# A change to a kernel

A Trainium2 kernel in raw Bass. Each change is traced through the code before it is run; then its result is given, and at the end why.

## The inputs

The reference program's inputs, by name, type and shape:

~~~text
x: float32 [2, 64, 1024]
ctx_4096: float32 [2, 1024, 1024]
L0_xattn_x1_scale: float32 [1]
L0_xattn_x1_zp: float32 [1]
L0_xattn_x2_scale: float32 [1]
L0_xattn_x2_zp: float32 [1]
L0_attn_in_proj_w: float32 [18560, 1024]
L0_attn_conv_w: float32 [10240, 1, 4]
L0_attn_conv_b: float32 [10240]
L0_attn_dt_bias: float32 [128]
L0_attn_A_log: float32 [128]
L0_attn_D: float32 [128]
L0_attn_norm_w: float32 [8192]
L0_attn_out_proj_w: float32 [1024, 8192]
L0_ffn_base_W: float32 [1024, 1024]
L0_ffn_router_W: float32 [8, 1024]
L0_ffn_lora_A: float32 [8, 1024, 16]
L0_ffn_lora_B: float32 [8, 16, 1024]
L1_xattn_W_lin1: float32 [128, 512]
L1_xattn_b_lin1: float32 [128]
L1_xattn_W_lin2: float32 [128, 512]
L1_xattn_b_lin2: float32 [128]
L1_xattn_W_conv1: float32 [64, 128]
L1_xattn_W_conv2: float32 [128, 128]
L1_xattn_W_conv3: float32 [64, 256]
L1_attn_weight: float32 [1024, 1024]
L1_attn_mask: int32 [1024, 1024]
L1_ffn_w12: float32 [2048, 1024]
L1_ffn_b12: float32 [2048]
L1_ffn_w3: float32 [1024, 1024]
L1_ffn_b3: float32 [1024]
~~~

## The kernel

This version passes the check below. Parts that the changes do not touch are left out, as marked.

~~~python
from contextlib import ExitStack
import concourse.bass as bass
from concourse import mybir
F32 = mybir.dt.float32
F16 = mybir.dt.float16
BF16 = mybir.dt.bfloat16
I32 = mybir.dt.int32
ALU = mybir.AluOpType
ACT = mybir.ActivationFunctionType
AX = mybir.AxisListType.X
P = 128
B, L, D = 2, 64, 1024
T = B * L
KC = D // P
HALF = 512
# ... lines 16 to 20 left out
NH, HD, NG, NS, CK = 128, 64, 8, 128, 4
# ... lines 22 to 27 left out
N = 1024
C = 64
NM = 4
WIN = 10
NHEAD = 4
CH = C // NHEAD
NT = N // P
BITS = 10
def fcopy(ap, dims, offset=0):
    return bass.AP(tensor=ap.tensor, offset=ap.offset + offset, ap=[list(ap.ap[0])] + [list(d) for d in dims])
class Kit:
# ... lines 39 to 42 left out
    def sem(self, name):
        return self.ctx.enter_context(self.nc.semaphore(name))
# ... lines 45 to 54 left out
def norm_vector(nc, v, k, n):
# ... lines 56 to 60 left out
    for i in range(2):
        cols = slice(i * HALF, (i + 1) * HALF)
        nc.vector.tensor_scalar(k.h[:, cols], k.x[:, cols], k.mv[:, 0:1], k.rstd[:, 0:1], ALU.subtract, ALU.mult).then_inc(n.stat, 1)
# ... lines 64 to 78 left out
def norm_copy_scalar(nc, act, k, n, banks=(0, 1)):
    act.wait_ge(n.turned, n.turns(1))
    nc.scalar.copy(k.hT[:, 0:4, :], k.ps[:, banks[0], :].rearrange("p (c t) -> p c t", t=P)).then_inc(n.copied, 1)
# ... lines 82 to 84 left out
def stage_quantised_product(nc, k, dr):
    CHUNKS, BUFS, KPC = 8, 8, 2
    with ExitStack() as ctx:
# ... lines 88 to 94 left out
        sc = k.sb("scales", [P, 4], F32, ctx)
# ... lines 96 to 101 left out
        s_x, s_sc, s_co = k.sem("q_x_in"), k.sem("q_scales_in"), k.sem("q_coords_in")
# ... lines 103 to 113 left out
        def _(sp):
            sp.dma_start(k.x[:, :], dr["x"]).then_inc(s_x, 16)
            for i, name in enumerate(("L0_xattn_x1_scale", "L0_xattn_x1_zp", "L0_xattn_x2_scale", "L0_xattn_x2_zp")):
                sp.dma_start(sc[:, i:i + 1], dr[name].partition_broadcast(P)).then_inc(s_sc, 16)
# ... lines 118 to 133 left out
        def _(pool):
            nc.gpsimd.memset(k.ident[:, :], 0.0).then_inc(s_const0, 1)
# ... lines 136 to 148 left out
        def _(v):
# ... lines 150 to 153 left out
            v.wait_ge(s_sc, 64)
            nc.vector.reciprocal(rec[:, 0:1], sc[:, 0:1]).then_inc(s_prm, 1)
            nc.vector.reciprocal(rec[:, 1:2], sc[:, 2:3]).then_inc(s_prm, 1)
            for i in range(2):
                nc.vector.tensor_scalar(off[:, i:i + 1], sc[:, 2 * i + 1:2 * i + 2], -1.0, QMID, ALU.mult, ALU.add).then_inc(s_prm, 1)
            nc.vector.tensor_tensor(s12[:, :], sc[:, 0:1], sc[:, 2:3], ALU.mult).then_inc(s_prm, 1)
            v.wait_ge(n.stat, n.stats(6))
            v.wait_ge(s_prm, 5)
            nc.vector.tensor_scalar(q1f, k.h[:, :], rec[:, 0:1], sc[:, 1:2], ALU.mult, ALU.add).then_inc(s_q1, 1)
# ... lines 163 to 165 left out
            nc.vector.tensor_scalar(q1[:, :], q1f, ROUND, ROUND + QMID, ALU.add, ALU.subtract).then_inc(s_q1, 1)
# ... lines 167 to 177 left out
            nc.vector.tensor_copy(k.coord[:, :], k.ps[:, 7, 0:B * 3 * NT]).then_inc(k.coord_ready, 1)
            for c in range(CHUNKS):
# ... lines 180 to 184 left out
                nc.vector.tensor_scalar(q2[:, b, kc:kc + KPC, :], buf, ROUND, ROUND + QMID, ALU.add, ALU.subtract).then_inc(s_q2, 1)
            v.wait_ge(s_mm, 1)
            v.wait_ge(s_q1, 9)
            for h in range(2):
                cols = slice(h * HALF, (h + 1) * HALF)
# ... lines 190 to 192 left out
            for h in range(2):
                cols = slice(h * HALF, (h + 1) * HALF)
# ... lines 195 to 201 left out
        def _(act):
# ... lines 203 to 206 left out
            for c in range(CHUNKS):
                if c == 2:
# ... lines 209 to 211 left out
                    for b in range(B):
                        nc.scalar.copy(q1z[:, b, :, b * L:(b + 1) * L], turned[:, :, b * L:(b + 1) * L]).then_inc(s_q1z, 1)
                buf = cbuf[c % BUFS]
                act.wait_ge(s_ctx[c % BUFS], 16 * (c // BUFS + 1))
                nc.scalar.activation(buf, buf, ACT.Identity, bias=sc[:, 3:4], scale=rec[:, 1:2]).then_inc(s_aff, 1)
        @block.tensor
        def _(pe):
            pe.wait_ge(s_const, 3)
            pe.wait_ge(s_co, 32)
            nc.tensor.transpose(k.ps[:, 7, 0:B * 3 * NT], crow[:, :], k.ident[0:B * 3 * NT, 0:B * 3 * NT]).then_inc(s_ct, 1)
# ... lines 222 to 242 left out
class SortKeys:
# ... lines 244 to 249 left out
    def link(self, ins):
        self.done += 1
        ins.then_inc(self.s_key, 1)
# ... lines 253 to 273 left out
        for var, order in enumerate(((0, 1, 2), (1, 0, 2))):
# ... lines 275 to 277 left out
    def transform(self, bits):
        vec, link = self.nc.vector, self.link
        X = [self.flat(1, i) for i in range(3)]
# ... lines 281 to 292 left out
    def finish(self):
        vec, w, link = self.nc.vector, self.w, self.link
        X = [self.flat(1, i) for i in range(3)]
# ... lines 296 to 317 left out
        vec.transpose(w.rows[:, :], self.k.keys[:, :]).then_inc(self.s_key, 1)
# ... lines 319 to 321 left out
def stage_mixer(nc, k, dr):
    TP = L + CK - 1
    NPAR = CK + 3
    G0 = 5
    with ExitStack() as ctx:
# ... lines 327 to 355 left out
        w.rows = sb("w_rows", [P, NM * B * NT])
        sem = lambda name: k.sem(f"m_{name}")
# ... lines 358 to 373 left out
        ps = k.ps
# ... lines 375 to 378 left out
        def _(sp):
# ... lines 380 to 382 left out
            def load_xg(g, q, first):
# ... lines 384 to 388 left out
                src = dr["w_in"][bass.ds(blk, 4)] if not first else dr["w_in"][blk:blk + 4]
                sp.dma_start(chunk(q), src.rearrange("j p c -> p j c")).then_inc(k.ring_in[q], 16)
            def load_out(g, h, first):
# ... lines 392 to 397 left out
                src = dr["w_out"][blk:blk + 4] if first else dr["w_out"][bass.ds(blk, 4)]
                sp.dma_start(chunk(4 + h), src.rearrange("j p c -> p j c")).then_inc(k.ring_in[4 + h], 16)
# ... lines 400 to 419 left out
            sp.dma_start(k.ring[:, 0:KC, :], dr["base_w"]).then_inc(k.moe_in, 16)
            sp.dma_start(k.ring[:, 8:10, :].rearrange("p a c -> p (a c)")[:, 0:KC * (ER + NE)], dr["lora_a_router"]).then_inc(k.moe_in, 16)
            sp.dma_start(k.ring[:, 10, :], dr["lora_b"]).then_inc(k.moe_in, 16)
        @block.tensor
        def _(pe):
            norm_tensor(nc, pe, k, n)
            pe.wait_ge(n.copied, n.copies)
            def project(weights, q, blocks):
                bank = q % 2
# ... lines 429 to 442 left out
            nc.tensor.transpose(ps[:, 2, P:2 * P], dta[:, :], k.ident[:, :]).then_inc(s_dtt, 1)
# ... lines 444 to 467 left out
            def group(g, first, final=False):
# ... lines 469 to 501 left out
                for h in range(GH):
                    for b in range(B):
                        rows = slice(b * L, (b + 1) * L)
# ... lines 505 to 518 left out
        def _(act):
# ... lines 520 to 528 left out
            def pad(bank, half):
                for b in range(B):
                    ins = nc.scalar.copy(xpad[:, 4 * half:4 * half + 4, b, CK - 1:TP],
                                         ps[:, bank, :].rearrange("p (j t) -> p j t", t=T)[:, :, b * L:(b + 1) * L])
                ins.then_inc(s_evac, 1)
# ... lines 534 to 554 left out
            def group(g, first, final=False):
# ... lines 556 to 574 left out
                for h in range(2):
# ... lines 576 to 578 left out
                    for j in range(4 * h, 4 * h + 4):
                        ins = nc.scalar.mul((xc if final else yn)[:, j, :], y[:, j, :], parg[:, j, CK + 2:CK + 3])
                    ins.then_inc(s_yn, 1)
# ... lines 582 to 589 left out
        def _(v):
# ... lines 591 to 619 left out
            def convolve(half, params, c):
                for i in range(CK):
# ... lines 622 to 624 left out
                    for j in range(4):
                        src, dst = xpad[:, 4 * half + j, :, tap:tap + L], xc[:, 4 * half + j, :].rearrange("p (b l) -> p b l", b=B)
                        if i == 0:
                            ins = vec.tensor_scalar(dst, src, params(j, tap), params(j, CK), ALU.mult, ALU.add)
                        else:
                            ins = vec.scalar_tensor_tensor(out=dst, in0=src, scalar=params(j, tap), in1=dst, op0=ALU.mult, op1=ALU.add)
                        ins.then_inc(s_cv, 1)
# ... lines 632 to 643 left out
            def rank(g):
                vec.tensor_copy(kcol[:, :], k.keys[:, bass.ds(g * NT, NT)]).then_inc(s_rk, 1)
# ... lines 646 to 659 left out
                vec.tensor_reduce(k.rank[:, bass.ds(g * NT, NT)], racc[:, :, :], AX, ALU.add).then_inc(s_rk, 1)
# ... lines 661 to 666 left out
            def after_out(g, bank=6):
# ... lines 668 to 671 left out
                for c in range(2):
                    cols = slice(c * HALF, (c + 1) * HALF)
                    vec.scalar_tensor_tensor(out=k.x[:, cols], in0=ps[:, bank + c, :], scalar=grs[:, 0:1], in1=k.x[:, cols],
                                             op0=ALU.mult, op1=ALU.add).then_inc(s_xup, 1)
            def group(g, first, final=False):
                if not first:
                    v.wait_ge(s_yn, 2 * g)
                vec.tensor_copy(parg[:, :, :].rearrange("p j c -> p (j c)"), par[:, bass.ds(g, 1), :].rearrange("p a c -> p (a c)")).then_inc(s_pg, 1)
# ... lines 680 to 693 left out
                vec.tensor_tensor(MT[:, :, :], decay[:, :, :], fcopy(gm[:, bass.ds(g, 1), :], [[0, GH], [1, L]]), ALU.mult).then_inc(s_M, 1)
# ... lines 695 to 698 left out
                for h in range(2):
                    v.wait_ge(s_xT, 2 * g + h + 1)
                    vec.tensor_tensor(xs[:, h * HALF:(h + 1) * HALF].rearrange("p (a d) -> p a d", d=HD),
                                      ps[:, 2 + h, :].rearrange("p (a d) -> p a d", d=HD),
                                      fcopy(dt_tok[:, bass.ds(g * GH + 8 * h, 8)], [[1, 8], [0, HD]]), ALU.mult).then_inc(s_xs, 1)
# ... lines 704 to 729 left out
        def _(pool):
            gp = nc.gpsimd
            gp.memset(tri_le[:, :], 1.0).then_inc(s_const0, 1)
            gp.memset(tri_gt[:, :], 0.0).then_inc(s_const0, 1)
            gp.memset(tri_s[:, :], 1.0).then_inc(s_const0, 1)
            gp.memset(ones[:, :], 1.0).then_inc(s_const, 1)
            gp.memset(xpad[:, :, :, :], 0.0).then_inc(s_const, 1)
# ... lines 737 to 740 left out
            for b in range(B):
                rows, cols = slice(b * L, (b + 1) * L), slice(b * L, (b + 1) * L)
# ... lines 743 to 745 left out
                gp.memset(tri_gt[rows, cols], 1.0).then_inc(s_const, 1)
# ... lines 747 to 750 left out
            def scaled_steps(g, first):
# ... lines 752 to 755 left out
                gp.tensor_tensor(seg_rhs[:, :, :], fcopy(adt_tok[:, bass.ds(g * GH, GH)], [[1, GH], [0, L]]),
                                 fcopy(tri_le[:, :], [[0, GH], [1, L]]), ALU.mult).then_inc(s_rhs, 1)
            def load_keys(g, first):
# ... lines 759 to 762 left out
                pool.dma_start(krow[:, :], bass.AP(tensor=row.tensor, offset=row.offset, ap=[[0, P], [1, N]])).then_inc(s_krow, 16)
                pool.dma_start(mchunk[:, :], dr["mask_t"][bass.ds(g * P, P), :]).then_inc(s_mch, 16)
            def gated(g, first):
                for h in range(2):
# ... lines 767 to 770 left out
                    gp.tensor_tensor(half(y), half(z), half(sgate), ALU.mult).then_inc(s_y, 1)
                pool.wait_ge(s_ysq, g + 1)
                for i, n in enumerate((4, 2, 1)):
# ... lines 774 to 776 left out
                    gp.tensor_tensor(flat(0), flat(0), flat(n), ALU.add).then_inc(s_sq, 1)
            pool.wait_ge(s_ext, 2)
            gp.partition_all_reduce(w.allmax[:, :], w.ext[:, :], P, bass.bass_isa.ReduceOp.max).then_inc(s_allmax, 1)
# ... lines 780 to 785 left out
            for q in range(4):
                pool.dma_start(bass.AP(tensor=keyd.tensor, offset=keyd.offset + q * row, ap=[[P, row], [row * P, 2], [1, row]]),
                               w.rows[q * row:(q + 1) * row, :].rearrange("c (a p) -> c a p", a=2)).then_inc(s_kd, 16)
# ... lines 789 to 799 left out
def stage_lora_experts(nc, k, dr):
    SCALING = 2.0
    with ExitStack() as ctx:
        sb = lambda name, shape, dt=F32: k.sb(name, shape, dt, ctx)
        prob, nmax, esum, ersum = sb("prob", [P, NE]), sb("nmax", [P, 1]), sb("esum", [P, 1]), sb("ersum", [P, 1])
        gt, eq, before = sb("gt", [P, NE, NE]), sb("eq", [P, NE, NE]), sb("before", [P, NE, NE])
        place, wsel = sb("place", [P, NE]), sb("wsel", [P, NE])
        mid, midT = sb("mid", [P, ER]), sb("midT", [P, T])
        sem = lambda name: k.sem(f"e_{name}")
# ... lines 809 to 811 left out
        ps = k.ps
# ... lines 813 to 818 left out
        def _(pe):
# ... lines 820 to 831 left out
            nc.tensor.transpose(ps[:, 5, 0:P], mid[:, :], k.ident[:, :]).then_inc(s_mt, 1)
            pe.wait_ge(s_mc, 1)
            for c in range(2):
                nc.tensor.matmul(ps[:, 3 + c, :], midT[:, :], k.ring[:, 10, c * HALF:(c + 1) * HALF], start=False, stop=True).then_inc(s_out, 1)
            hold_clock(nc, k, 7, 2 * HOLD)
        @block.scalar
        def _(act):
# ... lines 839 to 843 left out
            nc.scalar.copy(midT[:, :], ps[:, 5, 0:P]).then_inc(s_mc, 1)
            load_root(nc, k)
        @block.vector
        def _(v):
# ... lines 848 to 851 left out
            def link(ins):
                done[0] += 1
                ins.then_inc(s_r, 1)
# ... lines 855 to 877 left out
            vec.tensor_tensor(mid[:, :].rearrange("p (e r) -> p e r", e=NE), ps[:, 2, 0:ER].rearrange("p (e r) -> p e r", e=NE),
                              fcopy(wsel[:, :], [[1, NE], [0, RANK]]), ALU.mult).then_inc(s_r, 1)
            one_hots(range(4, PERMS))
            for c in range(2):
                cols = slice(c * HALF, (c + 1) * HALF)
                v.wait_ge(s_out, c + 1)
                vec.tensor_tensor(k.x[:, cols], ps[:, 3 + c, :], k.x[:, cols], ALU.add).then_inc(s_x, 1)
# ... lines 885 to 892 left out
def stage_sparse_linear_and_ffn(nc, k, dr, out):
    MB = D // P
    with ExitStack() as ctx:
# ... lines 896 to 900 left out
        sem = lambda name: k.sem(f"f_{name}")
# ... lines 902 to 905 left out
        ps = k.ps
        block = ctx.enter_context(nc.Block())
        @block.sync
        def _(sp):
# ... lines 910 to 916 left out
            for c in range(2):
                sp.wait_ge(s_fin, c + 1)
                sp.dma_start(out.rearrange("b l d -> (b l) d")[:, c * HALF:(c + 1) * HALF], k.x[:, c * HALF:(c + 1) * HALF]).then_inc(s_store, 16)
# ... lines 920 to 969 left out
        def _(v):
            norm_vector(nc, v, k, n5)
            norm_copy_vector(nc, v, k, n5)
            for c in range(2):
                cols = slice(c * HALF, (c + 1) * HALF)
                v.wait_ge(s_sp, c + 1)
                nc.vector.tensor_tensor(k.x[:, cols], ps[:, 2 + c, :], k.x[:, cols], ALU.add).then_inc(s_x, 1)
# ... lines 977 to 986 left out
            for c in range(2):
                cols = slice(c * HALF, (c + 1) * HALF)
                v.wait_ge(s_out, c + 1)
                nc.vector.tensor_tensor(k.x[:, cols], ps[:, 6 + c, :], k.x[:, cols], ALU.add).then_inc(s_fin, 1)
STEP, TRIO = 24, 3
STEPS = -(-N // STEP)
LEAD = WIN // 2
ROWS = TRIO * WIN
COLS = STEP * WIN
LASTN = N - LEAD - (STEPS - 1) * STEP + LEAD
REG = LASTN - LEAD
# ... lines 998 to 1000 left out
PERMS = 10
PRODUCTS = NM * B * NT
PHASES = 4
FIRST = 2 * PHASES
LAST = 3
TURN_LAG, PV_LAG, LINEAR_LAG, REDUCE_LAG = 2, 4, 5, 6
SCALE = 256.0
# ... lines 1008 to 1014 stand in the diff
def perm_buffer(layer, j):
    return (j if layer == 1 else PRODUCTS - 1 - j) % PERMS
class CloudConstants:
    def __init__(self, k):
        self.iota = k.sb("iota", [P, N], F16)
        self.X = [k.sb(f"X{u}", [P, 4, STEP // TRIO * 32], F16) for u in range(2)]
# ... lines 1021 to 1023 left out
        self.f16 = k.sb("f16", [P, N + STEP], F16)
        self.WC = [k.sb("WC1", [P, 3, P], BF16), k.sb("WC2", [P, 2, P], BF16)]
        self.lin_n, self.lin_c = k.sb("lin_n", [P, 2, 2, P], F32), k.sb("lin_c", [P, 2, NM, P], F32)
        self.conv, self.blin = k.sb("conv_t", [P, 2, P], F32), k.sb("b_lin", [P, 2, 1], F32)
        self.filled, self.shaped = k.sem("c_filled"), k.sem("c_shaped")
def cloud_constants(nc, pool, k, c):
    gp = nc.gpsimd
    for whole in (c.X[0], c.X[1], c.PP[0], c.PP[1], c.conv_d, c.blocks, c.f16, c.WC[0], c.WC[1]):
        gp.memset(whole[(slice(None),) * len(whole.shape)], 0.0).then_inc(c.filled, 1)
    gp.memset(c.rows_u[:, :], 1.0).then_inc(c.filled, 1)
    gp.memset(c.cols_v[:, :, :], -FAR).then_inc(c.filled, 1)
    gp.iota(c.iota[:, :], [[1, N]], base=0, channel_multiplier=0, allow_small_or_imprecise_dtypes=True).then_inc(c.filled, 1)
    pool.wait_ge(c.filled, 12)
    for q in range(4):
        gp.memset(c.blocks[32 * q:32 * q + 32, 32 * q:32 * q + 32], 1.0).then_inc(c.filled, 1)
    pool.wait_ge(c.filled, 16)
    made = 0
    for r in range(2):
        half = slice(r * C, (r + 1) * C)
        for m, cnt, value in ((c.rows_u[half, :].rearrange("p (s i) -> p s i", i=32), 4, 1.0), (c.cols_v[half, :, :], SLOTS, FAR)):
            gp.affine_select(out=m, in_=m, compare_op=ALU.is_ge, fill=0.0, base=0, pattern=[[0, cnt], [1, m.shape[2]]],
                             channel_multiplier=-WIN).then_inc(c.shaped, 1)
            pool.wait_ge(c.shaped, made + 1)
            gp.affine_select(out=m, in_=m, compare_op=ALU.is_ge, fill=0.0, base=WIN - 1, pattern=[[0, cnt], [-1, m.shape[2]]],
                             channel_multiplier=WIN).then_inc(c.shaped, 1)
            pool.wait_ge(c.shaped, made + 2)
            gp.affine_select(out=m, in_=m, compare_op=ALU.is_ge, fill=value, base=30, pattern=[[0, cnt], [0, m.shape[2]]],
                             channel_multiplier=-1).then_inc(c.shaped, 1)
            pool.wait_ge(c.shaped, made + 3)
            gp.affine_select(out=m, in_=m, compare_op=ALU.is_ge, fill=0.0, base=31, pattern=[[0, cnt], [0, m.shape[2]]],
# ... lines 1054 to 1056 left out
class Cloud:
    def __init__(self, k, ctx):
        sb = lambda name, shape, dt=F32: k.sb(name, shape, dt, ctx)
        made = k.cloud
        self.iota, self.X, self.PP, self.rows_u, self.cols_v = made.iota, made.X, made.PP, made.rows_u, made.cols_v
        self.conv_d, self.blocks, self.f16, self.WC = made.conv_d, made.blocks, made.f16, made.WC
        slots = lambda first, count: k.ring[:, first:first + count, :].rearrange("p a n -> p (a n)")
        self.perm = k.perm
# ... lines 1065 to 1070 stand in the diff
        self.fTr = k.ring[:, 0:4, :]
        self.S = [sb(f"S{u}", [P, 2 * SLOTS, ROWS]) for u in range(2)]
        self.mx = [sb(f"mx{u}", [P, 2 * SLOTS]) for u in range(2)]
        self.den = [sb(f"den{u}", [P, 2 * SLOTS]) for u in range(2)]
        self.PT = [sb(f"PT{u}", [P, 4, 2 * SLOTS, 32, 2], F16) for u in range(2)]
        self.PC = [sb(f"P_turned{u}", [P, 2 * SLOTS, 32, 2], F16) for u in range(2)]
        self.XR = [x.rearrange("p (s d) -> p s d", s=SLOTS) for x in (slots(7 + u // 2, 1).bitcast(F16)[:, u % 2 * N:(u % 2 + 1) * N] for u in range(PHASES))]
        self.OT = [sb(f"OT{u}", [P, 2, B, COLS]) for u in range(2)]
        self.step_sems = [k.sem(f"c_{i}") for i in ("X", "scores", "max", "shifted", "exp", "den", "P", "P_high", "P_low", "P_turned",
# ... lines 1080 to 1087 stand in the diff
        self.conv_2, self.flag = sb("conv3_last", [P, C]), sb("block_flags", [P, KC * 32])
        self.conv3_in = k.sem("conv3_in")
        self.WN = sb("WN", [P, 2, B, P])
        self.wparts, self.wrest = sb("WC_parts", [P, 3, P], BF16), sb("WC_rest", [P, P])
def stage_cloud_layer(nc, k, dr, c, layer):
    O = C * layer
    nb = 1 if layer == 1 else B
    with ExitStack() as ctx:
        sem = lambda name: k.sem(f"c{layer}_{name}")
# ... lines 1097 to 1109 stand in the diff
        def placed(it, ph):
            before = (layer - 1) * (STEPS - STEPS // 2 if ph % 2 == 0 else STEPS // 2)
            return it * 32 + 64 * before + (64 if ph % 2 == 0 else 32)
        s_end, s_std = sem("end"), sem("std")
        if layer == 1:
# ... lines 1115 to 1119 left out
        turns = n.turns if n else lambda count: count
        WC = c.WC[layer - 1]
        src = k.h if layer == 1 else c.f1
        ps = k.ps
        xt = [ps[:, bank, :].bitcast(F16) for bank in XT_BANK]
        block = ctx.enter_context(nc.Block())
        def walk(eng, body):
            for it in range(FIRST):
                body(it, lambda lag, it=it: (it - lag, (it - lag) % PHASES))
            with eng.Fori(FIRST // PHASES, (STEPS - LAST) // PHASES) as four:
# ... lines 1130 to 1135 left out
        after = lambda it, lag: not isinstance(it, int) or it >= lag
        @block.sync
        def _(sp):
            if layer == 1:
                for u in range(2):
                    sp.dma_start(c.PT[u][:, :, :, :, :].rearrange("p q s i w -> p q (s i w)"), fcopy(c.X[u][:, 0, :], [[0, 4], [1, N]])).then_inc(s_zero, 16)
            if layer == 1:
                sp.dma_start(c.conv_2[:, :], dr["conv3_last"]).then_inc(c.conv3_in, 16)
                for b in range(B):
                    rows = slice(b * C, (b + 1) * C)
# ... lines 1146 to 1162 stand in the diff
                u = ph % 2
                sp.wait_ge(s_turned, t0 + it + 1)
                if draining(it):
                    sp.wait_ge(s_PV, t0 + it - 1)
                for q in range(4):
                    quad = slice(32 * q, 32 * q + 32)
# ... lines 1169 to 1171 left out
        def _(pe):
            hold_clock(nc, k, 5, HOLD)
            def weight_products():
# ... lines 1175 to 1178 left out
                for m in range(NM):
                    nc.tensor.matmul(ps[:, 6, 2 * O:3 * O], lin_c[:, m, :], conv[:, 0:O], start=m == 0, stop=m == NM - 1)
                nc.tensor.matmul(ps[:, 6, 3 * P:3 * P + 1], conv[:, :], blin[:, :], start=True, stop=True).then_inc(s_wp, 1)
# ... lines 1182 to 1184 left out
            if layer == 1:
                norm_tensor(nc, pe, k, n)
            else:
                for i in halves:
                    for j in range(4):
# ... lines 1190 to 1220 stand in the diff
            else:
                pe.wait_ge(s_both, 16 * 2 * B)
            def scores(it, ph):
                if not inside(it):
                    return
                pe.wait_ge(s_X, t0 + it + 1)
                if after(it, 1):
                    pe.wait_ge(s_sub, t0 + it)
                X = c.X[ph % 2]
                for r in range(2):
                    half = slice(r * C, (r + 1) * C)
                    nc.tensor.matmul(ps[:, S_BANK + r, 0:COLS], c.rows_u[half, :], c.cols_v[half, :, :].rearrange("p s i -> p (s i)"),
                                     start=True, stop=False)
                for slot in range(SLOTS):
                    ab, G = slot // 2, slot % 2
                    for q in range(4):
                        at = (G * 4 + q) * 32
                        for r in range(2):
                            half = slice(r * C, (r + 1) * C)
                            mm = nc.tensor.matmul(ps[32 * q:32 * q + 32, S_BANK + r, slot * ROWS:(slot + 1) * ROWS], X[half, ab, at:at + 32],
                                                  X[half, ab, at:at + ROWS], start=False, stop=slot == SLOTS - 1)
                mm.then_inc(s_S, 1)
            def rows(it, ph):
                if not inside(it):
# ... lines 1245 to 1252 stand in the diff
                mm.then_inc(s_xt, 1)
            def weighted_rows(it, ph):
                if not inside(it):
                    return
                pe.wait_ge(s_PT[ph % 2], placed(it, ph))
# ... lines 1258 to 1261 left out
                for slot in range(SLOTS):
                    at = slot % 4 * 4 * ROWS
                    for part in range(2):
                        for r in range(2):
                            half = slice(r * C, (r + 1) * C)
                            mm = nc.tensor.matmul(ps[half, O_BANK + slot // 4, at:at + 4 * ROWS], XR[:, slot, half], PT[:, :, r * SLOTS + slot, 0:ROWS, part],
                                                  start=part == 0, stop=part == 1)
                mm.then_inc(s_PV, 1)
            def linear(it, ph):
# ... lines 1271 to 1276 left out
                if layer == 1:
                    centre = fcopy(c.f16[:, bass.ds(it * STEP + LEAD, STEP)], [[1, STEP], [0, WIN]])
                else:
                    centre = fcopy(c.both[:, 0, bass.ds(it * STEP + LEAD, STEP)], [[N + STEP, B], [1, STEP], [0, WIN]])
# ... lines 1281 to 1290 left out
            def step(it, lagged):
                scores(*lagged(0))
                rows(*lagged(0))
# ... lines 1294 to 1298 left out
            if layer == 2:
                pe.wait_ge(c.conv3_in, 16 * (1 + B))
                pe.wait_ge(s_sub, t0 + STEPS)
                for half in range(2):
                    cols = slice(half * HALF, (half + 1) * HALF)
                    nc.tensor.matmul(ps[:, half, :], c.conv_d[:, 0, :], k.h[:, cols], start=True, stop=False)
                    mm = nc.tensor.matmul(ps[:, half, :], c.conv_d[:, 1, :], c.f1[:, cols], start=False, stop=False)
# ... lines 1306 to 1309 left out
        def _(act):
            sc = nc.scalar
            if layer == 1:
                norm_scalar(nc, act, k, n)
            for made, half in enumerate(halves):
                act.wait_ge(s_turn, turns(made + 1))
                sc.mul(c.spl[:, 0, 4 * half:4 * half + 4, :], ps[:, half, :].rearrange("p (c t) -> p c t", t=P), SCALE).then_inc(s_spl, 1)
            if n:
# ... lines 1318 to 1334 stand in the diff
                act.wait_ge(s_PV, t0 + it + 1)
                if after(it, 2):
                    act.wait_ge(s_H, t0 + it - 1)
                sc.copy(c.OT[ph % 2][:, :, :, :].rearrange("p a b n -> p a (b n)"), ps[:, O_BANK:O_BANK + 2, 0:2 * COLS]).then_inc(s_O, 1)
            def copy_rows(it, ph):
# ... lines 1340 to 1342 left out
                sc.copy(c.XR[ph][:, :, :].rearrange("p s d -> p (s d)"), xt[ph % 2]).then_inc(s_XR, 1)
            def high_part(it, ph):
# ... lines 1345 to 1349 left out
                sc.copy(c.PP[ph % 2][:, :, 0:ROWS, 0], c.S[ph % 2][:, :, :]).then_inc(s_hi, 1)
            def exponentials(it, ph):
# ... lines 1352 to 1355 left out
                sc.activation(S, S, ACT.Exp, scale=float((NM * CH) ** -0.5)).then_inc(s_E, 1)
# ... lines 1357 to 1362 left out
            for b in range(nb):
                act.wait_ge(s_end, nb)
                sc.activation(c.stdb[:, b:b + 1], c.mvb[:, b, 1:2], ACT.Sqrt, bias=k.eps[:, 0:1]).then_inc(s_std, 1)
        @block.vector
        def _(v):
# ... lines 1368 to 1370 left out
            def second_part(at, whole, first, made):
                v.wait_ge(s_spl, spl0 + made)
                vec.scalar_tensor_tensor(out=at, in0=whole, scalar=SCALE, in1=first, op0=ALU.mult, op1=ALU.subtract).then_inc(s_wc, 1)
            def weights():
                v.wait_ge(s_wp, wp0 + 1)
                for b in range(B):
                    at = b * C if layer == 1 else 0
                    vec.tensor_copy(c.WN[:, :, b, at:at + O], ps[:, 6, 0:2 * O].rearrange("p (a o) -> p a o", a=2)).then_inc(s_wc, 1)
                vec.tensor_copy(c.cb[:, :], ps[:, 6, 3 * P:3 * P + 1]).then_inc(s_wc, 1)
                rest = ps[:, 6, 2 * O:3 * O]
                for s in range(3):
                    if s:
                        v.wait_ge(s_wc, wc0 + 2 + B + 2 * s)
                        vec.tensor_tensor(c.wrest[:, 0:O], rest, c.wparts[:, s - 1, 0:O], ALU.subtract).then_inc(s_wc, 1)
                        rest = c.wrest[:, 0:O]
                        v.wait_ge(s_wc, wc0 + 3 + B + 2 * s)
                    vec.tensor_copy(c.wparts[:, s, 0:O], rest).then_inc(s_wc, 1)
                v.wait_ge(s_wc, wc0 + 2 + B + 1 + 5)
                for b in range(B):
                    rows = slice(b * C, (b + 1) * C)
                    if layer == 1:
                        vec.tensor_copy(WC[rows, :, b * C:(b + 1) * C], c.wparts[rows, :, 0:O]).then_inc(s_wc, 1)
                    else:
                        vec.tensor_copy(WC[rows, 0:2 - b, :], c.wparts[rows, b:3:2, 0:O]).then_inc(s_wc, 1)
            for made, half in enumerate(halves):
# ... lines 1396 to 1402 stand in the diff
                    weights()
                if layer == 1 and j == 4 * NT:
# ... lines 1405 to 1411 stand in the diff
                for i in range(LEAD):
                    vec.tensor_copy(c.pre[:, :, i, 0:i + LEAD + 1], c.fsT[:, :, 0:i + LEAD + 1]).then_inc(s_fs, 1)
                    if i < LEAD - 1:
                        vec.tensor_copy(c.pre[:, :, i, i + LEAD + 1:WIN], ends(i + LEAD, [[0, WIN - i - LEAD - 1]])).then_inc(s_fs, 1)
            def reduce(it, ph):
# ... lines 1417 to 1420 left out
                cols = LASTN * WIN if last else COLS
                raw = c.f1[:, None, :] if layer == 1 else c.f2[:, :, :]
                H = ps[:, H_BANK + ph % 2, 0:nb * COLS].rearrange("p (b n) -> p b n", b=nb)
                for b in range(nb):
                    st = c.stats[:, b, it, :] if isinstance(it, int) else c.stats[:, b, bass.ds(it, 1), :].rearrange("p a s -> p (a s)")
                    vec.bn_stats(st, H[:, b, 0:cols])
                win = H.rearrange("p b (n j) -> p b n j", j=WIN)
                if last:
                    vec.tensor_reduce(raw[:, :, N - REG:N], win[:, :, 0:REG, :], AX, ALU.max)
                    ins = vec.tensor_reduce(raw[:, :, 0:LEAD], win[:, :, REG:LASTN, :], AX, ALU.max)
                else:
                    ins = vec.tensor_reduce(raw[:, :, bass.ds(it * STEP + LEAD, STEP)], win, AX, ALU.max)
                ins.then_inc(s_red, 1)
            def shift(it, ph):
# ... lines 1435 to 1444 left out
                vec.tensor_tensor(S[:, :, :].rearrange("p (r s) i -> p r s i", r=2), scores,
                                  fcopy(c.mx[u][:, :], [[SLOTS, 2], [1, SLOTS], [0, ROWS]]), ALU.subtract).then_inc(s_sub, 1)
# ... lines 1447 to 1476 left out
            vec.tensor_scalar(c.shift[:, 0:nb], c.mvb[:, 0:nb, 0], c.cb[:, 0:1], c.cb[:, 0:1], ALU.add, ALU.subtract).then_inc(s_end, 1)
# ... lines 1478 to 1481 left out
            for b in range(nb):
                vec.tensor_scalar(raws[b], raws[b], c.shift[:, b:b + 1], c.rsb[:, b:b + 1], ALU.subtract, ALU.mult).then_inc(s_end, 1)
            for b in range(nb):
                v.wait_ge(s_end, nb + 3 + b)
                vec.scalar_tensor_tensor(out=raws[b], in0=raws[b], scalar=0.2, in1=raws[b], op0=ALU.mult, op1=ALU.max).then_inc(s_end, 1)
            v.wait_ge(s_end, 3 * nb + 2)
        @block.gpsimd
        def _(pool):
# ... lines 1490 to 1504 stand in the diff
                u = ph % 2
                if after(it, 2):
                    pool.wait_ge(s_xt, t0 + it - 1)
                start, point, trio = [[c.W, 4], [1, WIN]], [[N, 4], [0, WIN]], lambda dims, cnt, step: [dims[0], [TRIO * step, cnt], [step, TRIO], dims[1]]
# ... lines 1509 to 1515 stand in the diff
                ins = gp.tensor_tensor(fcopy(c.X[u][:, 0, 0:1], full(cnt)),
                                       fcopy(c.fsT[:, 0, bass.ds(it * STEP, 1)], trio(start, cnt, 1)),
                                       fcopy(c.fTr[:, 0, bass.ds(it * STEP + LEAD, 1)], trio(point, cnt, 1)), ALU.subtract)
                if last:
                    gp.memset(c.X[u][:, :, LASTN // TRIO * 32 + LASTN % TRIO * WIN:], 0.0)
                    for i in range(cnt * TRIO, LASTN):
                        at = i // TRIO * 32 + i % TRIO * WIN
                        n0 = it * STEP + LEAD + i if i < REG else i - REG
                        near = c.fsT[:, :, n0 - LEAD:n0 - LEAD + WIN] if i < REG else c.pre[:, :, n0, :]
                        ins = gp.tensor_tensor(c.X[u][:, :, at:at + WIN], near, fcopy(c.fTr[:, 0, n0:n0 + 1], [[N, 4], [0, WIN]]), ALU.subtract)
                ins.then_inc(s_X, 1)
            def normalise(it, ph):
# ... lines 1528 to 1531 left out
                gp.tensor_tensor(S, S, fcopy(c.den[ph % 2][:, :], [[1, 2 * SLOTS], [0, ROWS]]), ALU.mult).then_inc(s_P, 1)
            def low_part(it, ph):
                if not inside(it):
                    return
                PP = c.PP[ph % 2]
                pool.wait_ge(s_hi, t0 + it + 1)
                gp.tensor_tensor(PP[:, :, 0:ROWS, 1], c.S[ph % 2][:, :, :], PP[:, :, 0:ROWS, 0], ALU.subtract).then_inc(s_lo, 1)
            def step(it, lagged):
# ... lines 1540 to 1546 stand in the diff
                pool.wait_ge(k.wt_in, 16)
                w = k.wt[:, :, :].rearrange("p k (n j) -> p (k n) j", j=32)
                gp.tensor_tensor(w, w, fcopy(c.flag[:, :], [[1, KC * 32], [0, 32]]), ALU.mult)
def stage_cloud_output(nc, k, dr, c):
    with ExitStack() as ctx:
        sb = lambda name, shape, dt=F32: k.sb(name, shape, dt, ctx)
        res = c.fsg[:, 0:NT // 2, :].rearrange("p t d -> p (t d)")
        stats, mv, std, rs = sb("o_stats", [P, 2, 6]), sb("o_mv", [P, 2]), sb("o_std", [P, 1]), sb("o_rs", [P, 1])
        sem = lambda name: k.sem(f"o_{name}")
        s_h, s_st, s_std, s_x = (sem(i) for i in ("h", "stat", "std", "x"))
        ps = k.ps
        block = ctx.enter_context(nc.Block())
        @block.tensor
        def _(pe):
            for half in range(2):
                cols = slice(half * HALF, (half + 1) * HALF)
                for b in range(B):
                    mm = nc.tensor.matmul(ps[b * C:(b + 1) * C, half, :], c.conv_2[:, :], c.f2[:, b, cols], start=False, stop=True)
# ... lines 1565 to 1567 left out
        def _(act):
            act.wait_ge(s_st, 3)
            nc.scalar.activation(std[:, :], mv[:, 1:2], ACT.Sqrt, bias=k.eps[:, 0:1]).then_inc(s_std, 1)
        @block.vector
        def _(v):
            vec = nc.vector
            for half in range(2):
                v.wait_ge(s_h, half + 1)
                vec.bn_stats(stats[:, half, :], ps[:, half, :]).then_inc(s_st, 1)
            v.wait_ge(s_st, 2)
            vec.bn_aggr(mv[:, :], stats[:, :, :]).then_inc(s_st, 1)
            v.wait_ge(s_std, 1)
            vec.reciprocal(rs[:, :], std[:, :]).then_inc(s_st, 1)
            v.wait_ge(s_st, 4)
            for half in range(2):
                cols = slice(half * HALF, (half + 1) * HALF)
                vec.tensor_scalar(res[:, cols], ps[:, half, :], mv[:, 0:1], rs[:, 0:1], ALU.subtract, ALU.mult).then_inc(s_st, 1)
            v.wait_ge(s_st, 6)
            vec.scalar_tensor_tensor(out=res[:, :], in0=res[:, :], scalar=0.2, in1=res[:, :], op0=ALU.mult, op1=ALU.max).then_inc(s_st, 1)
            v.wait_ge(s_st, 7)
            for half in range(2):
                cols = slice(half * HALF, (half + 1) * HALF)
                vec.tensor_tensor(k.x[:, cols], res[:, cols], k.x[:, cols], ALU.add).then_inc(s_x, 1)
# ... lines 1591 to 1599 left out
def host_layout(inp, np):
# ... lines 1601 to 1624 left out
    for layer, perm in ((1, (2, 0, 3, 1)), (2, (1, 3, 0, 2))):
# ... lines 1626 to 1632 left out
    d["conv3_diag"] = w[:2 * C].reshape(2, C, C).transpose(1, 0, 2)
    d["conv3_last"] = w[2 * C:]
    return {n: np.ascontiguousarray(v) for n, v in d.items()}
def build(nc, dr, out):
    with ExitStack() as ctx:
# ... lines 1638 to 1641 left out
        k.ident = k.sb("ident", [P, P], F32)
# ... lines 1643 to 1650 left out
        k.coord = k.sb("coord", [P, B * 3 * NT], F32)
        k.keys = k.sb("keys", [P, NM * B * NT], F32)
        k.rank = k.sb("rank", [P, NM * B * NT], F32)
        k.msum = k.sb("msum", [P, KC * 32], F32)
        k.ring_in = [k.sem(f"ring_in{i}") for i in range(6)]
        k.norm_stat, k.norm_std, k.norm_turned, k.norm_copied = (k.sem(f"norm_{i}") for i in ("stat", "std", "turned", "copied"))
        k.moe_in = k.sem("moe_in")
# ... lines 1658 to 1663 stand in the diff
        stage_quantised_product(nc, k, dr)
        stage_mixer(nc, k, dr)
        stage_lora_experts(nc, k, dr)
        stage_point_cloud(nc, k, dr)
        stage_sparse_linear_and_ffn(nc, k, dr, out)
def kernel(**inputs):
# ... lines 1670 to 1674 left out
    dr = {n: nc.dram_tensor(f"in_{n}", a.shape, mybir.dt.from_np(a.dtype), kind="ExternalInput").ap() for n, a in arrays.items()}
    out = nc.dram_tensor("out_0", (B, L, D), F32, kind="ExternalOutput").ap()
# ... lines 1677 to 1679 left out
~~~

## The check

Each version is built for the chip and then run in the instruction-level simulator with its race detector on. The run must end, and the outputs must be finite and agree with the reference within bounds. A version can fail by a data race, a semaphore race, a deadlock, NaN or inf, wrong values, a read of memory that it has not written, or a refusal by the build. The simulator fills memory that was never written with NaN and refuses most reads of bytes that still belong to an earlier tile.

## Change 1, to the kernel above

~~~diff
--- before.py
+++ after.py
@@ -1008,7 +1008,7 @@
 PARTS_AND_WEIGHTS = 2 + B + 1 + 5 + B
 def sort_order(layer, j):
     j = j if layer == 1 else PRODUCTS - 1 - j
-    return j // (NM * NT), j // NT % NM, j % NT
+    return j % B, j // (B * NT), j // B % NT
 def rank_column(layer, j):
     b, m, t = sort_order(layer, j)
     return (m * B + b) * NT + t
@@ -1065,6 +1065,7 @@
         self.spl = slots(9, 1).bitcast(F16).rearrange("p (s t c) -> p s t c", s=2, t=NT)
         self.both = sb("f16_both", [P, B, N + STEP], F16)
         self.fsg = slots(7, 2).rearrange("p (t d) -> p t d", t=NT)
+        self.sorted = [k.ring[:, 7 + u, :] for u in range(2)]
         self.W = N + WIN - 1 - LEAD
         self.fsT = sb("sortedT", [P, 4, self.W])
         self.pre = sb("first_windows", [P, 4, LEAD, WIN])
@@ -1080,8 +1081,9 @@
                                                     "X_turned", "X_rows", "PV", "O", "H", "reduced")]
         self.placed = [k.sem(f"c_P_placed{u}") for u in range(2)]
         self.order_sems = [k.sem(f"c_{i}") for i in ("split", "f16", "weight_products", "parts_and_weights", "centre_copied", "perm",
-                                                     "ordered", "rows", "sorted_turned", "sorted_copied", "windows")]
+                                                     "ordered", "sorted_rows", "placed_sorted", "placed_head", "placed_tail", "windows")]
         self.stats = sb("stats", [P, B, STEPS, 6])
+        self.rows_kept, self.kept = k.rows_kept, k.sem("c_rows_kept")
         self.mvb, self.stdb, self.rsb, self.shift, self.cb = sb("mvb", [P, B, 2]), sb("stdb", [P, B]), sb("rsb", [P, B]), sb("shift", [P, B]), sb("cb", [P, 1])
         self.f1, self.f2 = k.ring[:, 4, :], k.ring[:, 5:7, :]
         self.lin_n, self.lin_c, self.conv, self.blin = made.lin_n, made.lin_c, made.conv, made.blin
@@ -1097,13 +1099,15 @@
         if layer == 1:
             s_zero = sem("placed_zeros")
         s_turn = k.norm_turned if layer == 1 else sem("turned")
-        s_spl, s_f16, s_wp, s_wc, s_cc, s_perm, s_ord, s_row, s_st, s_sc, s_fs = c.order_sems
-        spl0, f160, wp0, wc0, cc0, perm0, ord0, row0, st0, sc0, fs0 = ((layer - 1) * i for i in (
-            2, 2, 1, PARTS_AND_WEIGHTS, 16 * B * NHEAD * NM, PRODUCTS - PERMS, PRODUCTS, B * NM, 8, 8, 2 * LEAD))
-        order = [sort_order(layer, j)[:2] for j in range(0, PRODUCTS, NT)]
+        s_spl, s_f16, s_wp, s_wc, s_cc, s_perm, s_ord, s_row, s_sc, s_head, s_tail, s_fs = c.order_sems
+        spl0, f160, wp0, wc0, cc0, perm0, ord0, row0, sc0, head0, tail0, fs0 = ((layer - 1) * i for i in (
+            2, 2, 1, PARTS_AND_WEIGHTS, 16 * B * NHEAD, PRODUCTS - PERMS, NM * NT, 2 * NM, 16 * 8 * (NM - 1), 16 * 8, 16 * 8, 2 * LEAD))
+        methods = [sort_order(layer, j)[1] for j in range(0, PRODUCTS, B * NT)]
         halves = (0, 1) if layer == 1 else (1, 0)
-        batches = (order[0][0], order[-1][0])
-        turned_order = [(half, a) for half in range(2) for a in range(2)]
+        heads = [(b, a, r) for b in range(B) for a in range(2) for r in range(2)]
+        def place_sorted(eng, i, b, a, r, cols):
+            at, to = b * C + (a * 2 + r) * CH, r * C + methods[i] * CH
+            return eng.dma_start(c.fsT[to:to + CH, a * B + b, cols], c.sorted[i % 2][at:at + CH, cols])
         (s_X, s_S, s_max, s_sub, s_E, s_den, s_P, s_hi, s_lo, s_turned, s_xt, s_XR, s_PV, s_O, s_H, s_red) = c.step_sems
         t0 = STEPS * (layer - 1)
         s_PT = c.placed
@@ -1146,17 +1150,29 @@
                     sp.dma_start(c.conv_d[rows, :, rows], dr["conv3_diag"]).then_inc(c.conv3_in, 16)
             if layer == 1:
                 sp.wait_ge(n.stat, n.stats(6))
+            sp.dma_start(c.rows_kept, src[:, :]).then_inc(c.kept, 16)
+            sp.wait_ge(c.kept, 16 * layer)
             for a in range(2):
                 for b in range(B):
                     for r in range(2):
-                        for m in range(NM):
-                            at, to = b * C + (a * 2 + r) * CH, r * C + m * CH
-                            sp.dma_start(c.fTr[to:to + CH, a * B + b, :], src[at:at + CH, :]).then_inc(s_cc, 16)
+                        at = b * C + (a * 2 + r) * CH
+                        sp.dma_start(c.fTr[r * C:(r + 1) * C, a * B + b, :].rearrange("(m c) n -> m c n", m=NM),
+                                     bass.AP(tensor=c.rows_kept.tensor, offset=c.rows_kept.offset + at * N, ap=[[0, NM], [N, CH], [1, N]])).then_inc(s_cc, 16)
             if layer == 2:
                 sp.wait_ge(s_f16, f160 + 2)
                 for to in range(2):
                     for b in range(B):
                         sp.dma_start(c.both[to * C:(to + 1) * C, b, :], c.f16[b * C:(b + 1) * C, :]).then_inc(s_both, 16)
+            for i in range(NM - 1):
+                sp.wait_ge(s_row, row0 + 2 * (i + 1))
+                for b, a, r in heads:
+                    place_sorted(sp, i, b, a, r, slice(0, N)).then_inc(s_sc, 16)
+            sp.wait_ge(s_row, row0 + 2 * NM - 1)
+            for b, a, r in heads[:4]:
+                place_sorted(sp, NM - 1, b, a, r, slice(0, HALF)).then_inc(s_head, 16)
+            sp.wait_ge(s_row, row0 + 2 * NM)
+            for b, a, r in heads:
+                place_sorted(sp, NM - 1, b, a, r, slice(HALF, N)).then_inc(s_tail, 16)
             def place(it, ph):
                 if not inside(it):
                     return
@@ -1190,31 +1206,28 @@
                         mm = nc.tensor.transpose(ps[:, i, j * P:(j + 1) * P], src[:, (4 * i + j) * P:(4 * i + j + 1) * P], k.ident[:, :])
                     mm.then_inc(s_turn, 1)
             hold_clock(nc, k, 5, 2 * HOLD)
-            for i, (b, m) in enumerate(order):
+            for i in range(NM):
+                bank = 2 * ((i + 1) % 2)
                 if i >= 2:
-                    pe.wait_ge(s_row, row0 + i - 1)
+                    pe.wait_ge(s_row, row0 + 2 * (i - 1))
                 for at in range(NT):
-                    j = i * NT + at
+                    j = (i * NT + at) * B
                     t = sort_order(layer, j)[2]
                     if i == 0 and at in (0, NT // 2):
                         pe.wait_ge(s_wc, wc0 + (1 if at == 0 else 2))
+                    if i == 1 and at == 0:
+                        pe.wait_ge(s_wc, wc0 + 2)
                     if j >= PERMS:
-                        pe.wait_ge(s_perm, perm0 + j - PERMS + 1)
-                    for pt in range(NT):
+                        pe.wait_ge(s_perm, perm0 + j - PERMS + B)
+                    for half in range(2):
                         for s in range(2):
-                            mm = nc.tensor.matmul(ps[:, (i + halves[0]) % 2, pt * C:(pt + 1) * C], c.perm[:, perm_buffer(layer, j), pt * P:(pt + 1) * P],
-                                                  c.spl[:, s, t, b * C:(b + 1) * C], start=at + pt + s == 0,
-                                                  stop=at == NT - 1 and pt == NT - 1 and s == 1)
+                            for x in range(B):
+                                b = sort_order(layer, j + x)[0]
+                                mm = nc.tensor.matmul(ps[b * C:(b + 1) * C, bank + half, :], c.spl[:, s, t, b * C:(b + 1) * C],
+                                                      c.perm[:, perm_buffer(layer, j + x), half * HALF:(half + 1) * HALF],
+                                                      start=at + s == 0, stop=at == NT - 1 and s == 1)
                     mm.then_inc(s_ord, 1)
-                if i % NM == NM - 1:
-                    pe.wait_ge(s_row, row0 + i + 1)
-                    for n_turned, (half, a) in enumerate(turned_order):
-                        g = i // NM * 4 + n_turned
-                        if g >= 2:
-                            pe.wait_ge(s_sc, sc0 + g - 1)
-                        for j in range(4):
-                            mm = nc.tensor.transpose(ps[:, 2 + g % 2, j * P:(j + 1) * P], c.fsg[:, 4 * half + j, a * P:(a + 1) * P], k.ident[:, :])
-                        mm.then_inc(s_st, 1)
+            pe.wait_ge(s_row, row0 + 2 * NM)
             pe.wait_ge(s_wc, wc0 + PARTS_AND_WEIGHTS)
             if layer == 1:
                 pe.wait_ge(s_f16, f160 + 2)
@@ -1245,8 +1258,6 @@
                     return
                 if after(it, 2):
                     pe.wait_ge(s_XR, t0 + it - 1)
-                elif it == 0:
-                    pe.wait_ge(s_sc, sc0 + 8)
                 for slot in range(SLOTS):
                     ab, G = slot // 2, slot % 2
                     mm = nc.tensor.transpose(xt[ph % 2][:, slot * P:(slot + 1) * P], c.X[ph % 2][:, ab, G * P:(G + 1) * P], k.identh[:, :])
@@ -1318,17 +1329,17 @@
                 act.wait_ge(n.stat, n.stats(6))
             sc.copy(c.f16[:, 0:N], src[:, :]).then_inc(s_f16, 1)
             sc.copy(c.f16[:, N:N + LEAD], src[:, 0:LEAD]).then_inc(s_f16, 1)
-            for i, (b, m) in enumerate(order):
+            for i in range(NM):
+                bank = 2 * ((i + 1) % 2)
                 act.wait_ge(s_ord, ord0 + NT * (i + 1))
-                if i == NM:
-                    act.wait_ge(s_st, st0 + 4)
-                sc.mul(fcopy(c.fsg[:, :, m * CH:], [[2 * P, NT], [C, NHEAD], [1, CH]]),
-                       ps[:, (i + halves[0]) % 2, :].rearrange("p (t h c) -> p t h c", t=NT, h=NHEAD), 1 / SCALE).then_inc(s_row, 1)
-                if i % NM == NM - 1:
-                    for n_turned, (half, a) in enumerate(turned_order):
-                        g = i // NM * 4 + n_turned
-                        act.wait_ge(s_st, st0 + g + 1)
-                        sc.copy(c.fsT[:, a * B + b, half * HALF:(half + 1) * HALF], ps[:, 2 + g % 2, :]).then_inc(s_sc, 1)
+                if i >= 2:
+                    act.wait_ge(s_sc, sc0 + 16 * 8 * (i - 1))
+                for half in range(2):
+                    sc.mul(c.sorted[i % 2][:, half * HALF:(half + 1) * HALF], ps[:, bank + half, :], 1 / SCALE).then_inc(s_row, 1)
+                    if i == NM - 1 and half == 0:
+                        act.wait_ge(s_row, row0 + 2 * NM - 1)
+                        for b, a, r in heads[4:]:
+                            place_sorted(act, i, b, a, r, slice(0, HALF)).then_inc(s_head, 16)
             def unload(it, ph):
                 if not inside(it):
                     return
@@ -1396,7 +1407,7 @@
                 second_part(c.spl[:, 1, 4 * half:4 * half + 4, :], ps[:, half, :].rearrange("p (c t) -> p c t", t=P),
                             c.spl[:, 0, 4 * half:4 * half + 4, :], made + 1)
             for j in range(PERMS, PRODUCTS):
-                v.wait_ge(s_ord, ord0 + j - PERMS + 1)
+                v.wait_ge(s_ord, ord0 + (j - PERMS) // B + 1)
                 at = rank_column(layer, j)
                 vec.tensor_scalar(c.perm[:, perm_buffer(layer, j), :], c.iota[:, :], k.rank[:, at:at + 1], None, ALU.is_equal).then_inc(s_perm, 1)
                 if j == 3 * NT:
@@ -1405,7 +1416,9 @@
                     v.wait_ge(s_sum, 1)
                     vec.tensor_scalar(c.flag[:, :], ps[:, 7, 0:KC * 32], 0.0, None, ALU.is_gt)
             def edges():
-                v.wait_ge(s_sc, sc0 + 8)
+                v.wait_ge(s_sc, layer * 16 * 8 * (NM - 1))
+                v.wait_ge(s_head, head0 + 16 * 8)
+                v.wait_ge(s_tail, tail0 + 16 * 8)
                 row = c.W
                 ends = lambda at, dims: fcopy(c.fsT[:, 0, at:], [[row, 4]] + dims)
                 vec.tensor_copy(c.fsT[:, :, N:row], ends(N - 1, [[0, row - N]])).then_inc(s_fs, 1)
@@ -1490,15 +1503,9 @@
             gp = nc.gpsimd
             if layer == 1:
                 pool.wait_ge(s_zero, 32)
-            pool.wait_ge(s_cc, cc0 + 16 * B * NHEAD * NM)
-            def first_differences():
-                for landed, a, count, b in ((4, 0, 2, batches[0]), (5, 0, 1, batches[1]), (6, 1, 1, batches[1])):
-                    pool.wait_ge(s_sc, sc0 + landed)
-                    ab = a * B + b
-                    ins = gp.tensor_tensor(fcopy(c.X[0][:, ab, :], [[B * STEP // TRIO * 32, count], [32, STEP // TRIO], [WIN, TRIO], [1, WIN]]),
-                                           fcopy(c.fsT[:, ab, :], [[B * c.W, count], [TRIO, STEP // TRIO], [1, TRIO], [1, WIN]]),
-                                           fcopy(c.fTr[:, ab, LEAD:], [[B * N, count], [TRIO, STEP // TRIO], [1, TRIO], [0, WIN]]), ALU.subtract)
-                ins.then_inc(s_X, 1)
+            pool.wait_ge(s_cc, cc0 + 16 * B * NHEAD)
+            pool.wait_ge(s_sc, sc0 + 16 * 8 * (NM - 1))
+            pool.wait_ge(s_head, head0 + 16 * 8)
             def differences(it, ph):
                 if not inside(it):
                     return
@@ -1509,7 +1516,7 @@
                 full = lambda cnt: [[STEP // TRIO * 32, 4], [32, cnt], [WIN, TRIO], [1, WIN]]
                 last = isinstance(it, int) and it == STEPS - 1
                 if isinstance(it, int) and it == 2:
-                    pool.wait_ge(s_sc, sc0 + 8)
+                    pool.wait_ge(s_tail, tail0 + 16 * 8)
                 if last:
                     pool.wait_ge(s_fs, fs0 + 2 * LEAD)
                 cnt = REG // TRIO if last else STEP // TRIO
@@ -1540,7 +1547,7 @@
                 normalise(*lagged(0))
                 differences(*lagged(-2))
                 low_part(*lagged(0))
-            first_differences()
+            differences(0, 0)
             differences(1, 1)
             walk(pool, step)
             if layer == 2:
@@ -1658,6 +1665,7 @@
         k.coord_ready = k.sem("coord_ready")
         k.ps = ctx.enter_context(nc.psum_tensor("ps", [P, 8, HALF], F32))
         k.lin_in, k.wt_in, k.w3_in = k.sem("lin_in"), k.sem("wt_in"), k.sem("w3_in")
+        k.rows_kept = nc.dram_tensor("cloud_rows", [P, N], F32).ap()
         k.cloud = CloudConstants(k)
         k.ring, k.wt = k.sb("ring", [P, 16, D], F32), k.sb("wt", [P, KC, D], F32)
         k.perm = k.ring[:, 16 - PERMS // 2:16, :].rearrange("p a n -> p (a n)").bitcast(F16).rearrange("p (u n) -> p u n", n=N)
~~~

### Trace

1. The hunks, in order.
- `sort_order`: j now maps to b = j % 2, m = j // 16, t = j // 2 % 8.
- `Cloud`: `self.sorted` is ring slots 7 and 8; the semaphore list gains `sorted_rows`, `placed_sorted`, `placed_head`, `placed_tail`; `rows_kept` is in DRAM with semaphore `kept`.
- Layer preamble: new bases, `methods`, `heads`, `place_sorted`.
- Sync: src to DRAM, eight `fTr` broadcasts, then placement DMAs from `c.sorted` to `c.fsT`.
- Tensor: channel-major products in banks 0 to 3; transposes removed; the `s_sc` wait in `rows` removed.
- Scalar: unload into `c.sorted`, plus four head DMAs.
- Vector: `s_ord` divisor, `edges` waits.
- GpSimd: `first_differences` replaced by `differences(0, 0)`, with new waits.
- `build`: DRAM tensor `cloud_rows`.

2. Product order. PRODUCTS = 4*2*8 = 64. Layer 1: j = 0, 1 are (b 0, m 0, t 0) and (b 1, m 0, t 0); j = 62, 63 are m 3, t 7. Layer 2 mirrors this: j = 0 is b 1, m 3, t 7. `perm_buffer` gives layer 2 j = 0..9 the buffers of layer 1 products 63..54, the last ten made. `rank_column` calls `sort_order`, so it follows. The first ten come from `one_hots`, whose body is left out.

3. Perm handshake. PE at j waits `perm0 + j - PERMS + B`: j = 10 needs 2 (products 10 and 11), j = 62 needs 54, which is all of them. Vector at j = 10 waits `ord0 + 1`, the group of products 0 and 1; at j = 63 it waits 27, covering group 26 (products 52 and 53). `s_ord` rises once per (i, at), 32 per layer, matching `ord0 = NM * NT`. Buffer 0 is overwritten only after its pair is done. No cycle here.

4. Accumulation. Are two groups open in one zero region? Outputs are `ps[b * C:(b + 1) * C, bank + half, :]`: b = 0 is quadrants 0 and 1, b = 1 is quadrants 2 and 3, each 512 fp32, one full bank. `start=at + s == 0` fires once per region. The Trainium skill's PSUM page states the region as bank × written quadrants, so the two never clear each other. Operands are fp16, K = 128, M = 64, N = 512; legal.

5. Banks. i = 0 uses 2 and 3, i = 1 uses 0 and 1, i = 2 uses 2 and 3, i = 3 uses 0 and 1. Banks 0 and 1 hold the turned source at first; i = 1 waits `wc0 + 2`, both `second_part` reads, each behind its `s_spl`. i = 2 waits `s_row >= row0 + 2`, both halves of i = 0; i = 3 waits 4. Before scoring, `pe.wait_ge(s_row, row0 + 2 * NM)` covers every unload. The removed `s_sc` wait in `rows` is covered by this and by `s_X`.

6. Values. The product gives channel by sorted position, scaled by `1 / SCALE`. `place_sorted` takes rows b*64 + (2a+r)*16 to partitions r*64 + m*16, plane a*B+b. The `fTr` copies use the same source row and plane, so the subtraction pairs equal channels. `methods` reads j = 0, 16, 32, 48: 0..3, or 3..0 in layer 2. Correct.

7. The `fTr` destination. `c.fTr[r * C:(r + 1) * C, a * B + b, :].rearrange("(m c) n -> m c n", m=NM)` has dims m (16 partitions), c (1 partition), n. Its second dim steps partitions. The Trainium skill's DMA page warns that an SBUF-side pattern with a non-leading dim of whole partitions mis-addresses on the chip. Whether the simulator follows flat indexing is not stated. This stays an open risk of wrong values or stray writes, not a certain one. The DRAM source is ordered by `sp.wait_ge(c.kept, 16 * layer)`.

8. `c.sorted` against `XR`. XR[0] and XR[1] lie in slot 7, XR[2] in columns 0 to 511 of slot 8, XR[3] in columns 512 to 1023. The first `s_X` follows the GpSimd waits on all of `s_sc` and `s_head`, so XR[0] to XR[2] are written after the reads of slot 7 and of the lower half of slot 8. XR[3] follows `s_X` of it = 3, behind the `s_tail` wait at it = 2. Closed.

9. First windows. it = 0 and 1 read `fsT` columns below about 60, inside the head half. `edges` waits for all three semaphores; `layer * 16 * 8 * (NM - 1)` is 384 or 768, equal to sc0 + 384. Totals for `s_head`: 4 from sync and 4 from scalar, 128, waited only as a total. `s_tail`: 128, total only. Neither is ambiguous.

10. Reuse of `c.sorted` in the scalar loop. i = 0 writes sorted[0], `s_row` = 2. i = 1 writes sorted[1], `s_row` = 4. i = 2 rewrites sorted[0] after `act.wait_ge(s_sc, sc0 + 16 * 8 * (i - 1))`, that is 128. Which increments can form 128? Sync runs `sp.wait_ge(s_row, row0 + 2 * (i + 1))` and then eight DMAs, each `.then_inc(s_sc, 16)`. For i = 0 the wait is 2; for i = 1 it is 4. Sync waits on nothing between them that shows the i = 0 DMAs have landed.

11. Does something else order them? `s_row` = 4 comes from the scalar engine after `s_ord` 16; PE i = 1 waits on `s_wc` and `s_perm`, and neither depends on `s_sc`. So the i = 1 DMAs may be in flight beside those of i = 0, up to sixteen DMAs on one semaphore. The Trainium skill's DMA page says that completion is not FIFO per issuing engine, and that with two DMAs in flight on one semaphore a wait can pass on the later one's increments. Thus 128 can be made of seven DMAs of i = 0 and one of i = 1. The same holds at i = 3: 256 against increments of i = 2, issued once `s_row` is 6.

12. Consequence. The wait guards the overwrite of sorted[0] by `sc.mul(c.sorted[i % 2]...)`. If it is met by the wrong increments, a placement DMA may still be reading the old rows. In practice eight small DMAs probably finish during the PE work of i = 1, so the values may come out right, but the ordering is unproved. Elsewhere, streams with DMAs in flight are split: `s_ctx[c % BUFS]`, `k.ring_in[q]`, `placed` by parity. The intermediate wait on `s_sc` has no such split.

13. Deadlock check. Scalar i = 2 needs the sync DMAs of i = 0, which need `s_row` 2 and the earlier sync waits (in layer 1 `n.stat`, then `kept`, and in layer 2 `s_f16`, raised before the scalar loop). For i = 3, half 0, scalar waits on its own `s_row` 7. No cycle.

14. Weighing. The ambiguous `s_sc` wait at i = 2 of layer 1 is met first and exists on every schedule for a checker that does not take DMA completions as ordered. The overwrite race is its consequence and comes after it. The partition-stepping `fTr` pattern ranks below, since its treatment in the simulator is unknown. The forecast is a semaphore race on `placed_sorted`; a pass would need DMAs of one queue to be treated as completing in order.

Verdict before the run: it fails with a semaphore race (chance of passing: 27 in 100).

### Result

The version was refused by the build.

~~~text
AssertionError: Cannot rearrange SBTensorHandle or PSumTensorHandle across different partitions
  line 1675, in build: stage_point_cloud(nc, k, dr)
  line 1604, in stage_point_cloud: stage_cloud_layer(nc, k, dr, c, 1)
  line 1141, in stage_cloud_layer: @block.sync
  line 1159, in _: sp.dma_start(c.fTr[r * C:(r + 1) * C, a * B + b, :].rearrange("(m c) n -> m c n", m=NM),
~~~

## Trying a fix

Step 7 named the line: `"(m c) n -> m c n"` splits SBUF's partitions, refused at line 1159. Slicing each `m` while merging `b` along the free dimension makes sixteen copies, so both `s_cc` counts become `16 * NHEAD * NM`. Step 10's `s_sc` race also needs an ordering wait.

~~~diff
--- before.py
+++ after.py
@@ -1102,5 +1102,5 @@
         s_spl, s_f16, s_wp, s_wc, s_cc, s_perm, s_ord, s_row, s_sc, s_head, s_tail, s_fs = c.order_sems
         spl0, f160, wp0, wc0, cc0, perm0, ord0, row0, sc0, head0, tail0, fs0 = ((layer - 1) * i for i in (
-            2, 2, 1, PARTS_AND_WEIGHTS, 16 * B * NHEAD, PRODUCTS - PERMS, NM * NT, 2 * NM, 16 * 8 * (NM - 1), 16 * 8, 16 * 8, 2 * LEAD))
+            2, 2, 1, PARTS_AND_WEIGHTS, 16 * NHEAD * NM, PRODUCTS - PERMS, NM * NT, 2 * NM, 16 * 8 * (NM - 1), 16 * 8, 16 * 8, 2 * LEAD))
         methods = [sort_order(layer, j)[1] for j in range(0, PRODUCTS, B * NT)]
         halves = (0, 1) if layer == 1 else (1, 0)
@@ -1154,9 +1154,9 @@
             sp.wait_ge(c.kept, 16 * layer)
             for a in range(2):
-                for b in range(B):
-                    for r in range(2):
-                        at = b * C + (a * 2 + r) * CH
-                        sp.dma_start(c.fTr[r * C:(r + 1) * C, a * B + b, :].rearrange("(m c) n -> m c n", m=NM),
-                                     bass.AP(tensor=c.rows_kept.tensor, offset=c.rows_kept.offset + at * N, ap=[[0, NM], [N, CH], [1, N]])).then_inc(s_cc, 16)
+                for r in range(2):
+                    for m in range(NM):
+                        at, to = (a * 2 + r) * CH, r * C + m * CH
+                        sp.dma_start(c.fTr[to:to + CH, a * B:(a + 1) * B, :],
+                                     bass.AP(tensor=c.rows_kept.tensor, offset=c.rows_kept.offset + at * N, ap=[[N, CH], [C * N, B], [1, N]])).then_inc(s_cc, 16)
             if layer == 2:
                 sp.wait_ge(s_f16, f160 + 2)
@@ -1166,4 +1166,6 @@
             for i in range(NM - 1):
                 sp.wait_ge(s_row, row0 + 2 * (i + 1))
+                if i:
+                    sp.wait_ge(s_sc, sc0 + 16 * 8 * i)
                 for b, a, r in heads:
                     place_sorted(sp, i, b, a, r, slice(0, N)).then_inc(s_sc, 16)
@@ -1504,5 +1506,5 @@
             if layer == 1:
                 pool.wait_ge(s_zero, 32)
-            pool.wait_ge(s_cc, cc0 + 16 * B * NHEAD)
+            pool.wait_ge(s_cc, cc0 + 16 * NHEAD * NM)
             pool.wait_ge(s_sc, sc0 + 16 * 8 * (NM - 1))
             pool.wait_ge(s_head, head0 + 16 * 8)
~~~

Every `fTr` destination now keeps partitions in dimension 0, and its DRAM source has the same shape, 16 by 2 by 1024. Sixteen increments of 16 give 256, the new wait and layer base. The added wait on `s_sc` orders each placement batch after the previous one's completion, so Scalar's 128 and 256 have one meaning; it waits only on issued copies, so no cycle arises. Other faults hidden by the refusal, perhaps in left-out lines, remain the main risk. Chance of passing: 70 in 100.

The patched version passed the check.

The run confirms that the patched version builds and passes, though not on a chip. It does not test the `s_sc` wait alone, so the run does not prove that hunk necessary. The patch cures the build fault and orders the placement batches on `s_sc`, those of `i` = 0 to 2. The head and tail copies of `i` = 3 still do not wait for the batch of `i` = 2, so "each placement batch" in the try says too much. It gives up eight `fTr` copies for sixteen, and the overlap between successive batches on `s_sc`. A semaphore per parity of `i` for `c.sorted`, which was not tried, would keep that overlap: the batch of `i` = 2 is issued only after Scalar's wait at `i` = 2, so each wait would count one batch.

## Why change 1 failed

The builder does not let a `rearrange` of an `SBTensorHandle` or `PSumTensorHandle`, as here, split its partitions over two dims; that rule is in the message. Before the change, a Python loop over the methods gave each copy 16 partitions in dim 0, and no `rearrange` was needed.

On a chip. The build refuses this version, so no program exists and nothing reaches a chip.

The trace in hindsight. Step 7 quoted the right line and saw that its second dim steps partitions, but took up only how the chip or simulator would address it. It did not ask whether the builder would accept the view, though the check lists a refusal by the build as a way to fail. Step 14 ranked it below a race that needs a program to exist. The printed line was enough to see that dim 0 is split and to raise that question; the rule itself is known from the message.

The fault of steps 10 to 12 was not reached by the failing run, and the patched version closed it before any run could show it. The code supports it: the increments of the second batch came neither after Scalar's wait nor after the increments that the wait counted. Step 14's claim that a pass would need DMAs of one queue to complete in order fitted only that fault.

To carry over. When a change adds a `rearrange` to a slice of an `SBTensorHandle` or `PSumTensorHandle`, check whether it rearranges across partitions, as by splitting dim 0 into several dims; the builder refuses that, and a refusal comes before any race.
